# A change to a kernel

A Trainium2 kernel in raw Bass. Each change is traced through the code before it is run; then its result is given, and at the end why.

## The inputs

From the reference program:

~~~python
kernel_name = 'mk_adaln_ffn_d1_seqx_r4_0e0580'
~~~

The reference program's inputs, by name, type and shape:

~~~text
x: float32 [128, 64, 512]
cond_1024: float32 [128, 256]
L0_cond_W3: float32 [256, 512]
L0_cond_b3: float32 [512]
L0_cond_W2: float32 [512, 512]
L0_cond_b2: float32 [512]
L0_ffn_gate_w: float32 [64, 512]
L0_ffn_w_gate: float32 [64, 512, 352]
L0_ffn_w_up: float32 [64, 512, 352]
L0_ffn_w_down: float32 [64, 352, 512]
L0_ffn_sw_gate: float32 [512, 704]
L0_ffn_sw_up: float32 [512, 704]
L0_ffn_sw_down: float32 [704, 512]
~~~

## The kernel

This version passes the check below. Parts that the changes do not touch are left out, as marked.

~~~python
import concourse.bass as bass
from concourse import mybir
from contextlib import ExitStack
F32 = mybir.dt.float32
F32R = mybir.dt.float32r
I32 = mybir.dt.int32
ALU = mybir.AluOpType
ACT = mybir.ActivationFunctionType
AX = mybir.AxisListType.X
P = 128
TOPK = 6
CAP = 64
EXP_UNDERFLOW = -87.3365447
TAKEN = 5.0
SENTINEL = 1.0
def adaln_moe_ffn_kernel(nc, x, cond, W3, b3, W2, b2, gate_w, w_gate, w_up, w_down,
                         sw_gate, sw_up, sw_down, out):
    B, N, D = x.shape
    T = B * N
    Q = cond.shape[1]
    E, _, I = w_gate.shape
    IS = sw_gate.shape[1]
    CH = 512
    NCH = T // CH
    J = CH // P
    KC = D // P
    QC = Q // P
    BPT = P // N
    BPC = CH // N
    NT = IS // P
    TAIL = IS - NT * P
    KT = NT + 1
    GT = 2 * NT + 1
    ROW = D + E
    IT = -(-I // P)
    ITAIL = I - (IT - 1) * P
    NP = E // 2
    NR = CAP // 8
    ND = NCH // 2
    PPC = NP // ND
    assert P == 2 * CAP and N == CAP and TAIL == P // 2 and B == P and E == 64 and NP == PPC * ND and PPC == 4
    xf = x.rearrange("b n d -> (b n) d")
    of = out
    table = nc.dram_tensor("table", [T + CAP, ROW], F32, kind="Internal").ap()
    hT = nc.dram_tensor("hT", [ND, P, KC * CH], F32, kind="Internal").ap()
    def chunk_of(v):
        return 2 * v + 1 if v < ND else 2 * (v - ND)
    ctx = ExitStack()
    with ctx:
        arena_bytes = 207 * 1024 + 512
        ctx.enter_context(nc.sbuf_tensor("arena", [P, arena_bytes // 4], F32))
        base = nc.sbuf_base - arena_bytes
        class Place:
            def __init__(self, at):
                self.at = at
            def __call__(self, name, shape, dt=F32):
                n = 4
                for s in shape[1:]:
                    n *= s
                t = nc.alloc_sbuf_tensor_at(name, shape, dt, offset=self.at)
                self.at += -(-n // 32) * 32
                assert self.at <= base + arena_bytes, (name, self.at - base)
                return t
        def sem(name):
            return ctx.enter_context(nc.semaphore(name))
# ... lines 66 to 77 left out
        outst = keep("outst", [P, 2, D])
# ... lines 79 to 150 left out
        bank = [ctx.enter_context(nc.psum_tensor(f"bank{i}", [P, 512], F32)) for i in range(8)]
        class Sems:
# ... lines 153 to 200 left out
            down_taken = sem("down_taken")
# ... lines 202 to 212 left out
            edown_filled = sem("edown_filled")
            y_ready = sem("y_ready")
            x_kept = sem("x_kept")
            added = sem("added")
        s = Sems
        stage_loaded = [sem(f"stage_loaded{n}") for n in range(3)]
        x_loaded = [sem(f"x_loaded{n}") for n in range(2)]
        scores_stored = [sem(f"scores_stored{n}") for n in range(2)]
        xr_loaded = [sem(f"xr_loaded{n}") for n in range(2)]
        out_stored = [sem(f"out_stored{n}") for n in range(2)]
        gathered = [sem(f"gathered{n}") for n in range(3)]
        gate_in = [[sem(f"gate_in{n}_{e}") for e in range(2)] for n in range(2)]
        up_in = [[sem(f"up_in{n}_{e}") for e in range(2)] for n in range(2)]
        down_in = [sem(f"down_in{e}") for e in range(2)]
        def wait(eng, semaphore, value):
            if value > 0:
                eng.wait_ge(semaphore, value)
# ... lines 230 to 233 left out
        def stage_view(n, k, w):
            return stage[n % 3][:, 0:k * w].rearrange("p (k w) -> p k w", k=k)
        pieces = [([(w2v, stage_view(0, KC, D))], [(w2h[:, :, :], w2l[:, :, :], stage_view(0, KC, D))])]
        for src, at in ((sgv, 0), (suv, 1)):
# ... lines 238 to 253 left out
        SPLITS = splits_before[len(pieces)]
        assert (GT + J) % 3 == 0
        def xm_tile(t, j):
            return t[:, :, j * P:(j + 1) * P]
        def xm_place(n, j):
            return (prod if n % 2 == 1 and j >= 2 else xm)[:, j % 2, :]
        def logits_bank(n):
            return bank[3] if n % 2 == 0 else bank[6]
        def sums_after(p):
            return 2 * (p + 1) + 2 * min((p + 1) // PPC, ND - 1)
        def down_place(v, j):
            return outst2[:, j % 2, :] if v >= ND and j >= 2 else outst[:, j % 2, :]
        MERGE_STEPS = 1 + 2 * NR
        ROUTE_STEPS = 6
        LAST = NCH - 1
        block = ctx.enter_context(nc.Block())
        @block.sync
        def _(sp):
            def load_x(n):
                if n >= 2:
                    sp.wait_ge(s.xt_filled, J * (n - 1))
                sp.dma_start(x32[:, n % 2, :, :],
                             xf[n * CH:(n + 1) * CH, :].rearrange("(j p) d -> p j d", p=P)).then_inc(x_loaded[n % 2], 16)
            def keep_x(n):
                sp.dma_start(of[n * CH:(n + 1) * CH, :].rearrange("(p r) d -> p (r d)", p=P),
                             xf[n * CH:(n + 1) * CH, :].rearrange("(p r) d -> p (r d)", p=P)).then_inc(s.x_kept, 16)
            def store_hT(u):
                sp.wait_ge(s.cond_taken, KC * (2 * u + 1))
                sp.dma_start(hT[u], h32[:, :, :].rearrange("p k t -> p (k t)")).then_inc(s.hT_stored, 16)
            def load_hT(u):
                sp.wait_ge(s.hT_stored, 16 * (u + 1))
                if u == 0:
                    sp.wait_ge(s.rows_filled, KC * NCH)
                sp.wait_ge(s.hh_ready, KC * (NCH + u))
                sp.wait_ge(s.hl_ready, KC * (NCH + u))
                sp.dma_start(h32[:, :, :].rearrange("p k t -> p (k t)"), hT[u]).then_inc(s.h_loaded, 16)
            def store_rows(n):
                sp.wait_ge(s.rows_taken, KC * (n + 1))
                sp.dma_start(table[n * CH:(n + 1) * CH, 0:D].rearrange("(j p) r -> p j r", p=P),
                             hrow[:, :, :]).then_inc(s.rows_stored, 16)
            def store_scores(n):
                sp.wait_ge(s.scores_ready, n + 1)
                sp.dma_start(table[n * CH:(n + 1) * CH, D:ROW].rearrange("(j p) r -> p j r", p=P),
                             sc[:, n % 2, :, :]).then_inc(scores_stored[n % 2], 16)
            def load_xr(v, j):
                wait(sp, out_stored[j % 2], 16 * (2 * v + j // 2))
                if v == 0 and j < 2:
                    sp.wait_ge(s.stage_split_l, SPLITS)
                at = chunk_of(v) * CH + j * P
                sp.dma_start(outst[:, j % 2, :], xf[at:at + P, :]).then_inc(xr_loaded[j % 2], 16)
            def store_out(v, j):
                sp.wait_ge(s.down_taken, J * v + j + 1)
                at = chunk_of(v) * CH + j * P
                sp.dma_start(of[at:at + P, :], outst[:, j % 2, :]).then_inc(out_stored[j % 2], 16)
            gv = w_gate.rearrange("e (p kc) n -> e p (kc n)", kc=KC)
            uv = w_up.rearrange("e (p kc) n -> e p (kc n)", kc=KC)
            def load_gate(p):
                wait(sp, s.egate_filled, p - 1)
                for e in range(2):
                    sp.dma_start(wg[p % 2][e][:, :], gv[p + NP * e]).then_inc(gate_in[p % 2][e], 16)
            def load_up(p):
                wait(sp, s.eup_filled, p - 1)
                for e in range(2):
                    sp.dma_start(wu[p % 2][e][:, :], uv[p + NP * e]).then_inc(up_in[p % 2][e], 16)
            def load_down(p):
                wait(sp, s.edown_filled, p)
                for e in range(2):
                    src = w_down[p + NP * e]
                    sp.dma_start(wd[e][:, 0:IT - 1, :],
                                 src[0:(IT - 1) * P, :].rearrange("(i p) d -> p i d", p=P)).then_inc(down_in[e], 16)
                    sp.dma_start(wd[e][0:ITAIL, IT - 1, :], src[(IT - 1) * P:I, :]).then_inc(down_in[e], 16)
# ... lines 325 to 330 left out
            def load_piece(n):
                if n >= 3:
                    sp.wait_ge(s.stage_split_l, splits_before[n - 2])
                for src, dst in pieces[n][0]:
                    sp.dma_start(dst, src).then_inc(stage_loaded[n % 3], 16)
# ... lines 336 to 341 left out
            sp.dma_start(table[T:T + CAP, :], zrows[:, 0:ROW]).then_inc(s.pads_stored, 16)
            sp.dma_start(of[T:T + CAP, :], zrows[:, 0:D]).then_inc(s.pads_stored, 16)
            load_piece(3)
            load_piece(4)
# ... lines 346 to 378 left out
            load_hT(0)
            sp.wait_ge(s.cond_filled, KC * NCH)
            load_gate(0)
            load_up(0)
            sp.wait_ge(s.logits_filled, NCH)
            load_gate(1)
            load_up(1)
            sp.wait_ge(s.rows_stored, 16 * NCH)
            for n in range(2):
                sp.wait_ge(scores_stored[n], 16 * ND)
            load_down(0)
            v = ND - 1
            store_out(v, 0)
            load_xr(v, 2)
            store_out(v, 1)
            load_xr(v, 3)
            store_out(v, 2)
            store_out(v, 3)
            for p in range(NP):
                if p > 0:
                    load_down(p)
                if p + 2 < NP:
                    load_gate(p + 2)
                    load_up(p + 2)
                if p % PPC == 1 and p // PPC + 1 < ND:
                    load_hT(p // PPC + 1)
            for q in range(2):
                sp.wait_ge(out_stored[q], 32 * ND)
            sp.wait_ge(s.x_kept, 16 * ND)
            sp.wait_ge(s.pads_stored, 32)
            sp.wait_ge(s.added, 16 * (2 * NP + 2 * ND))
        @block.gpsimd
        def _(pool):
            nc.gpsimd.memset(ident[:, :], 0.0).then_inc(s.consts_ident, 1)
            pool.wait_ge(s.consts_ident, 1)
            nc.gpsimd.affine_select(out=ident[:, :], in_=ident[:, :], compare_op=ALU.not_equal, fill=1.0, base=0,
                                    pattern=[[-1, P]], channel_multiplier=1).then_inc(s.consts_ident, 1)
            nc.gpsimd.iota(tokrank[:, :], pattern=[[-P, T // P]], base=T, channel_multiplier=-1,
                           allow_small_or_imprecise_dtypes=True).then_inc(s.slotno_ready, 1)
            nc.gpsimd.iota(slot_no[:, :], pattern=[[0, 2], [1, CAP]], base=0, channel_multiplier=0,
                           allow_small_or_imprecise_dtypes=True).then_inc(s.slotno_ready, 1)
            for n, (_, parts) in enumerate(pieces):
                for k, (h_part, l_part, src) in enumerate(parts):
                    pool.wait_ge(s.stage_split_h, splits_before[n] + k + 1)
                    nc.gpsimd.tensor_tensor(l_part, src, h_part.bitcast(F32),
                                            ALU.subtract).then_inc(s.stage_split_l, 1)
            def gather(p):
                wait(pool, s.y_ready, p - 2)
                nc.gpsimd.indirect_dma_start(
                    out=hg[p % 3][:, :], out_offset=None, in_=table,
                    in_offset=bass.IndirectOffsetOnAxis(ap=idx_pair[:, p:p + 1], axis=0)).then_inc(gathered[p % 3], 16)
            def after_sums(count):
                wait(pool, s.added, 16 * count)
            def scatter(p):
                for e, idx in ((0, idx_pair[0:CAP, p:p + 1]), (1, idx_hi[:, p:p + 1])):
                    pool.wait_ge(s.y_ready, p + 1)
                    after_sums(sums_after(p) - 2 + e)
                    nc.gpsimd.indirect_dma_start(
                        out=of, out_offset=bass.IndirectOffsetOnAxis(ap=idx, axis=0),
                        in_=ysc[p % 3][e * CAP:(e + 1) * CAP, :], in_offset=None,
                        compute_op=ALU.add).then_inc(s.added, 16)
            def add_out(v, half):
                pool.wait_ge(s.down_taken, J * v + 2 * half + 2)
                after_sums(sums_after(PPC * (v - ND) + PPC - 2 if v < 2 * ND - 1 else NP - 1))
                at = chunk_of(v) * CH + 2 * half * P
                nc.gpsimd.dma_start(of[at:at + 2 * P, :].rearrange("(j p) d -> p j d", p=P),
                                    (outst2 if half else outst)[:, :, :],
                                    accum_op=ALU.add).then_inc(s.added, 16)
            pool.wait_ge(s.slots_ready, 1)
            pool.wait_ge(s.rows_stored, 16 * NCH)
            for n in range(2):
                pool.wait_ge(scores_stored[n], 16 * ND)
            pool.wait_ge(s.pads_stored, 32)
            pool.wait_ge(s.xt_filled, J * NCH)
            for p in range(3):
                gather(p)
            for q in range(2):
                pool.wait_ge(out_stored[q], 32 * ND)
            pool.wait_ge(s.x_kept, 16 * ND)
            for p in range(NP):
                pool.wait_ge(s.y_ready, p + 1)
                if p + 3 < NP:
                    gather(p + 3)
                scatter(p)
                if (p % PPC == PPC - 2 and p < NP - 2) or p == NP - 1:
                    for half in range(2):
                        add_out(ND + p // PPC, half)
            pool.wait_ge(s.added, 16 * (2 * NP + 2 * ND))
        @block.scalar
        def _(act):
            def copy(o, i):
                return nc.scalar.activation(o, i, ACT.Copy)
            def split_xm(n, j):
                if j == 0:
                    wait(act, s.cond_filled, KC * n)
                act.wait_ge(s.xm_ready, J * n + j + 1)
                copy(xm_tile(xmh, j), xm_place(n, j).rearrange("p (k t) -> p k t", k=KC)).then_inc(s.xmh_ready, 1)
            def take_cond(n, oc):
# ... lines 477 to 479 left out
                if oc == 0:
                    wait(act, s.lraw_filled, n)
                    wait(act, s.gu_filled, GT * (n // 2))
                    wait(act, s.hT_stored, 16 * ((n + 1) // 2))
                nc.scalar.activation(h32[:, oc, :], bank[5 + oc % 2][:, :], ACT.Relu,
# ... lines 485 to 487 left out
            def take_rows(n, oc):
                if oc == 0:
                    wait(act, s.rows_stored, 16 * n)
                act.wait_ge(s.rows_filled, KC * n + oc + 1)
                copy(hrow[:, :, oc * P:(oc + 1) * P],
                     bank[7][:, :].rearrange("p (j f) -> p j f", j=J)).then_inc(s.rows_taken, 1)
            def take_lraw(n):
                act.wait_ge(s.lraw_filled, n + 1)
                wait(act, s.logits_filled, n)
                copy(lsb[:, :], bank[5][:, :]).then_inc(s.lraw_taken, 1)
            def exp_scores(n):
                act.wait_ge(s.z_ready, n + 1)
                wait(act, s.scores_ready, n)
                nc.scalar.activation(ez[:, :, :], z[:, :, :], ACT.Exp).then_inc(s.exp_ready, 1)
            def silu(v, i):
                t = min(2 * i, GT - 1)
                act.wait_ge(s.gu_filled, GT * v + t + 1)
                wait(act, s.al_ready, KT * v + i - 1)
                m = TAIL if i == NT else P
                nc.scalar.activation(prod[0:m, i % 2, :], bank[t % 3][0:m, :], ACT.Silu).then_inc(s.silu_ready, 1)
            def split_a(v, i):
                if i == 0:
                    wait(act, s.down_filled, J * v)
                    if v == 0:
                        act.wait_ge(s.stage_split_l, SPLITS)
                act.wait_ge(s.prod_ready, KT * v + i + 1)
                m = TAIL if i == NT else P
                copy(ah[0:m, i, :], prod[0:m, i % 2, :]).then_inc(s.ah_ready, 1)
            def split_piece(n):
                act.wait_ge(stage_loaded[n % 3], 16 * loads_before[n])
                for h_part, _, src in pieces[n][1]:
                    copy(h_part, src).then_inc(s.stage_split_h, 1)
# ... lines 520 to 602 left out
            for i in range(ND):
                body(i)
            def split_h(u):
                act.wait_ge(s.h_loaded, 16 * (u + 1))
                act.wait_ge(s.gu_filled, GT * (ND + u))
                for k in range(KC):
                    copy(hh[:, k, :], h32[:, k, :]).then_inc(s.hh_ready, 1)
            def take_rowsT(p):
                if p < NP:
                    act.wait_ge(s.rowsT_filled, p + 1)
                    copy(hgt[:, :, :], bank[5][:, :].rearrange("p (k t) -> p k t", k=KC)).then_inc(s.rowsT_ready, 1)
            def silu_expert(p):
                act.wait_ge(s.egate_filled, p + 1)
                wait(act, s.eact_ready, p)
                nc.scalar.activation(esilu[:, :], bank[3][:, 0:I], ACT.Silu).then_inc(s.esilu_ready, 1)
            def unit(u):
                v, p = ND + u, PPC * u
                silu(v, 0)
                split_a(v, 0)
                if u == 0:
                    take_rowsT(0)
                silu(v, 1)
                silu_expert(p)
                split_a(v, 1)
                silu(v, 2)
                take_rowsT(p + 1)
                split_a(v, 2)
                silu(v, 3)
                silu_expert(p + 1)
                split_a(v, 3)
                silu(v, 4)
                take_rowsT(p + 2)
                split_a(v, 4)
                silu(v, 5)
                split_a(v, 5)
                silu_expert(p + 2)
                take_rowsT(p + 3)
                split_h(u + 1)
                silu_expert(p + 3)
                take_rowsT(p + 4)
            def last_unit():
                v, p = 2 * ND - 1, NP - PPC
                silu(v, 0)
                split_a(v, 0)
                silu_expert(p)
                silu(v, 1)
                take_rowsT(p + 1)
                split_a(v, 1)
                silu(v, 2)
                silu_expert(p + 1)
                split_a(v, 2)
                take_rowsT(p + 2)
                silu(v, 3)
                silu_expert(p + 2)
                split_a(v, 3)
                take_rowsT(p + 3)
                silu(v, 4)
                split_a(v, 4)
                silu_expert(p + 3)
                silu(v, 5)
                split_a(v, 5)
            split_h(0)
            for u in range(ND - 1):
                unit(u)
            last_unit()
        @block.vector
        def _(dve):
            def lower(o, full, high):
                return nc.vector.tensor_tensor(o, full, high.bitcast(F32), ALU.subtract)
            def take_xt(n, j):
                def xt(q):
                    return bank[3 + q][:, :].rearrange("p (k b t) -> p k b t", k=KC, b=BPT)
                def xm4(q):
                    return xm_place(n, j + q).rearrange("p (k b t) -> p k b t", k=KC, b=BPT)
                def of_batches(t, q):
                    at = n * BPC + (j + q) * BPT
                    return t[:, :, at:at + BPT]
                def spread(t):
                    return t.unsqueeze(3).to_broadcast([P, KC, BPT, N])
# ... lines 682 to 690 left out
                for q in range(2):
# ... lines 692 to 694 left out
                    if n % 2 == 0:
                        wait(dve, s.xml_ready, J * (n - (1 if j < 2 else 0)) + q + 1)
                    elif j < 2:
                        dve.wait_ge(s.xml_ready, J * (n - 1) + q + 3)
# ... lines 699 to 706 left out
            def split_xm(n, j):
                dve.wait_ge(s.xmh_ready, J * n + j + 1)
                lower(xm_tile(xml, j), xm_place(n, j).rearrange("p (k t) -> p k t", k=KC),
                      xm_tile(xmh, j)).then_inc(s.xml_ready, 1)
            def split_h(n, oc):
                dve.wait_ge(s.hh_ready, KC * n + oc + 1)
                lower(hl[:, oc, :], h32[:, oc, :], hh[:, oc, :]).then_inc(s.hl_ready, 1)
            def product(v, i):
                t = min(2 * i + 1, GT - 1)
                dve.wait_ge(s.gu_filled, GT * v + t + 1)
                dve.wait_ge(s.silu_ready, KT * v + i + 1)
                m, up0 = (TAIL, TAIL) if i == NT else (P, 0)
                nc.vector.tensor_tensor(prod[0:m, i % 2, :], bank[t % 3][up0:up0 + m, :], prod[0:m, i % 2, :],
                                        ALU.mult).then_inc(s.prod_ready, 1)
            def split_a(v, i):
                dve.wait_ge(s.ah_ready, KT * v + i + 1)
                if i < NT:
                    lower(al[:, i, :], prod[:, i % 2, :], ah[:, i, :]).then_inc(s.al_ready, 1)
                else:
                    lower(ah[TAIL:P, NT, :], prod[0:TAIL, i % 2, :], ah[0:TAIL, NT, :]).then_inc(s.al_ready, 1)
            def take_down(v, j):
                dve.wait_ge(s.down_filled, J * v + j + 1)
                if v < ND:
                    dve.wait_ge(xr_loaded[j % 2], 16 * (2 * v + j // 2 + 1))
                    nc.vector.tensor_tensor(outst[:, j % 2, :], bank[(GT + j) % 3][:, :], outst[:, j % 2, :],
                                            ALU.add).then_inc(s.down_taken, 1)
                else:
                    u = v - ND
                    if u > 0:
                        dve.wait_ge(s.added, 16 * (sums_after(PPC * (u - 1) + PPC - 2) + 2))
                    elif j < 2:
                        dve.wait_ge(out_stored[j % 2], 32 * ND)
                    nc.vector.tensor_copy(down_place(v, j), bank[(GT + j) % 3][:, :]).then_inc(s.down_taken, 1)
            step = [0]
            def link(op):
                step[0] += 1
                op.then_inc(s.route_step, 1)
                dve.wait_ge(s.route_step, step[0])
# ... lines 745 to 765 left out
            def score(n):
                dve.wait_ge(s.exp_ready, n + 1)
                link(nc.vector.reduce_sum(ssum[:, :], ez[:, :, :], AX))
                link(nc.vector.reciprocal(rsum[:, :], ssum[:, :]))
                wait(dve, scores_stored[n % 2], 16 * (n // 2))
                nc.vector.tensor_tensor(sc[:, n % 2, :, :], ez[:, :, :],
                                        rsum[:, :].unsqueeze(2).to_broadcast([P, J, E]),
                                        ALU.mult).then_inc(s.scores_ready, 1)
            def take_ranksT(i):
                dve.wait_ge(s.ranksT_filled, i + 1)
                wait(dve, s.merge_step, MERGE_STEPS * i)
                nc.vector.tensor_copy(cand[:, CAP:CAP + CH], bank[7][:, :]).then_inc(s.merge_step, 1)
            def merge(i, r):
                eight = first[:, 8 * r:8 * r + 8]
# ... lines 780 to 786 left out
            def merges(i, rounds):
                for r in rounds:
                    merge(i, r)
# ... lines 790 to 880 left out
            def combine():
                done = [0]
                def then(op):
                    done[0] += 1
                    op.then_inc(s.final_step, 1)
                    dve.wait_ge(s.final_step, done[0])
                dve.wait_ge(s.merge_step, MERGE_STEPS * ND)
                nc.vector.tensor_copy(both[:, 0:CAP], first[0:E, :])
# ... lines 889 to 894 left out
            def slot_ranks():
                done = [0]
                def then(op):
                    done[0] += 1
                    op.then_inc(s.rank_step, 1)
                    dve.wait_ge(s.rank_step, done[0])
                for half in range(2):
                    op = nc.vector.tensor_copy(firstp[:, half * CAP:(half + 1) * CAP], final[half * NP:(half + 1) * NP, :])
                then(op)
                then(nc.vector.scalar_tensor_tensor(out=slotp[:, :], in0=firstp[:, :], scalar=0.0, in1=slot_no[:, :],
                                                    op0=ALU.is_equal, op1=ALU.mult))
                nc.vector.tensor_tensor(slotp[:, :], slotp[:, :], firstp[:, :], ALU.subtract).then_inc(s.rank_step, 1)
            def slot_rows():
                dve.wait_ge(s.slots_filled, 1)
                nc.vector.tensor_scalar(idx_pair[:, :], bank[5][:, 0:NP], float(T), None, ALU.add)
                nc.vector.tensor_scalar(idx_hi[:, :], bank[5][0:CAP, NP:2 * NP], float(T), None,
                                        ALU.add).then_inc(s.slots_ready, 1)
# ... lines 912 to 937 left out
            for i in range(ND):
                body(i)
            def product_expert(p):
                dve.wait_ge(s.esilu_ready, p + 1)
                dve.wait_ge(s.eup_filled, p + 1)
                wait(dve, s.eactT_filled, p)
                nc.vector.tensor_tensor(eact[:, :], bank[4][:, 0:I], esilu[:, :], ALU.mult).then_inc(s.eact_ready, 1)
            def take_eactT(p):
                dve.wait_ge(s.eactT_filled, p + 1)
                wait(dve, s.edown_filled, p)
                nc.vector.tensor_copy(eactT[:, 0:IT - 1, :],
                                      bank[7][:, 0:(IT - 1) * P].rearrange("p (i t) -> p i t", t=P))
                nc.vector.tensor_copy(eactT[0:ITAIL, IT - 1, :],
                                      bank[7][0:ITAIL, (IT - 1) * P:IT * P]).then_inc(s.eactT_ready, 1)
            def scale_y(p):
                if p < 0:
                    return
                dve.wait_ge(s.edown_filled, p + 1)
                if p >= 3:
                    dve.wait_ge(s.added, 16 * sums_after(p - 3))
                for e in range(2):
                    rows = slice(e * CAP, (e + 1) * CAP)
                    at = D + e * NP + p
                    op = nc.vector.tensor_scalar(ysc[p % 3][rows, :], bank[6][rows, :],
                                                 hg[p % 3][rows, at:at + 1], None, ALU.mult)
                op.then_inc(s.y_ready, 1)
            def unit(u):
                v, p = ND + u, PPC * u
                product(v, 0)
                split_a(v, 0)
                scale_y(p - 1)
                product_expert(p)
                product(v, 1)
                split_a(v, 1)
                take_eactT(p)
                product(v, 2)
                split_a(v, 2)
                scale_y(p)
                product_expert(p + 1)
                product(v, 3)
                split_a(v, 3)
                take_eactT(p + 1)
                product(v, 4)
                product(v, 5)
                split_a(v, 4)
                split_a(v, 5)
                scale_y(p + 1)
                product_expert(p + 2)
                take_down(v, 0)
                take_eactT(p + 2)
                for k in range(KC):
                    split_h(NCH + u + 1, k)
                take_down(v, 1)
                take_down(v, 2)
                scale_y(p + 2)
                product_expert(p + 3)
                take_down(v, 3)
                take_eactT(p + 3)
            def last_unit():
                v, p = 2 * ND - 1, NP - PPC
                product(v, 0)
                split_a(v, 0)
                scale_y(p - 1)
                product_expert(p)
                take_eactT(p)
                product(v, 1)
                split_a(v, 1)
                scale_y(p)
                product_expert(p + 1)
                product(v, 2)
                take_eactT(p + 1)
                split_a(v, 2)
                scale_y(p + 1)
                product_expert(p + 2)
                product(v, 3)
                take_eactT(p + 2)
                split_a(v, 3)
                product(v, 4)
                split_a(v, 4)
                scale_y(p + 2)
                product_expert(p + 3)
                product(v, 5)
                split_a(v, 5)
                take_eactT(p + 3)
                take_down(v, 0)
                scale_y(p + 3)
                for j in range(1, J):
                    take_down(v, j)
            for u in range(ND - 1):
                unit(u)
            last_unit()
        @block.tensor
        def _(pe):
            def three(o, st_h, st_l, mv_h, mv_l, first_mm, last_mm):
                nc.tensor.matmul(o, st_h, mv_h, start=first_mm, stop=False)
                nc.tensor.matmul(o, st_h, mv_l, start=False, stop=False)
                return nc.tensor.matmul(o, st_l, mv_h, start=False, stop=last_mm)
            def transpose_x(n, j):
                if j == 0:
# ... lines 1037 to 1043 left out
            def cond_tile(n, oc):
# ... lines 1045 to 1048 left out
                if oc == 1:
                    wait(pe, s.z_ready, n if n % 2 == 0 else n - 1)
                wait(pe, s.cond_taken, KC * n + oc - 1)
                for k in range(KC):
# ... lines 1053 to 1077 left out
            def logits(n):
# ... lines 1079 to 1086 left out
                op.then_inc(s.logits_filled, 1)
            def gu_tile(v, t):
                if t == 0:
                    h = KC * (2 * v + 2) if v < ND else KC * (NCH + v - ND + 1)
                    pe.wait_ge(s.hh_ready, h)
                    pe.wait_ge(s.hl_ready, h)
                if t < 3:
                    wait(pe, s.down_taken, J * (v - 1) + t + 2 if v > 0 else 0)
                else:
                    u = t - 3
                    if u % 2 == 0:
                        pe.wait_ge(s.silu_ready, KT * v + u // 2 + 1)
                    else:
                        pe.wait_ge(s.prod_ready, KT * v + u // 2 + 1)
                for k in range(KC):
                    op = three(bank[t % 3][:, :], gu[:, t, 0, k, :], gu[:, t, 1, k, :], hh[:, k, :], hl[:, k, :],
                               k == 0, k == KC - 1)
                op.then_inc(s.gu_filled, 1)
            def ranksT(i):
# ... lines 1106 to 1113 left out
                op.then_inc(s.ranksT_filled, 1)
            def down_tile(v, j):
                if j == 0 and v == 0:
                    pe.wait_ge(s.stage_split_l, SPLITS)
                if j == 3:
                    pe.wait_ge(s.down_taken, J * v + 1)
                o = bank[(GT + j) % 3][:, :]
                t = slice(j * P, (j + 1) * P)
                for k in range(NT):
                    if j == 0:
                        pe.wait_ge(s.al_ready, KT * v + k + 1)
                        if k == 0:
                            pe.wait_ge(s.silu_ready, KT * v + NT)
                    three(o, ah[:, k, t], al[:, k, t], sdh[:, k, :], sdl[:, k, :], k == 0, False)
                if j == 0:
                    pe.wait_ge(s.al_ready, KT * (v + 1))
                nc.tensor.matmul(o, ah[:, NT, t], sdh[:, NT, :], start=False, stop=False)
                op = nc.tensor.matmul(o, ah[:, NT, t], sdl[:, NT, :], start=False, stop=True)
                op.then_inc(s.down_filled, 1)
# ... lines 1133 to 1215 left out
            for i in range(ND):
                body(i)
            def rowsT(p):
                if p >= NP:
                    return
                pe.wait_ge(gathered[p % 3], 16 * (p // 3 + 1))
                wait(pe, s.rowsT_ready, p)
                v = hg[p % 3][:, 0:D].rearrange("t (p k) -> t k p", k=KC)
                for k in range(KC):
                    op = nc.tensor.transpose(bank[5][:, k * P:(k + 1) * P], v[:, k, :], ident[:, :])
                op.then_inc(s.rowsT_filled, 1)
            def expert_gate_up(p):
# ... lines 1228 to 1230 left out
                if p == 0:
                    pe.wait_ge(s.z_ready, NCH)
                    pe.wait_ge(s.xm_ready, J * NCH)
                for w, o, came, free, filled in ((wg, bank[3], gate_in, s.esilu_ready, s.egate_filled),
                                                 (wu, bank[4], up_in, s.eact_ready, s.eup_filled)):
# ... lines 1236 to 1244 left out
            def actT(p):
                pe.wait_ge(s.eact_ready, p + 1)
                wait(pe, s.eactT_ready, p)
                for it in range(IT):
                    m = ITAIL if it == IT - 1 else P
                    op = nc.tensor.transpose(bank[7][0:m, it * P:(it + 1) * P], eact[:, it * P:it * P + m], ident[:, :])
                op.then_inc(s.eactT_filled, 1)
            def expert_down(p):
                if p < 0:
                    return
                pe.wait_ge(s.eactT_ready, p + 1)
                wait(pe, s.y_ready, p)
                for e in range(2):
                    pe.wait_ge(down_in[e], 32 * (p + 1))
                for it in range(IT):
                    m = ITAIL if it == IT - 1 else P
                    for e in range(2):
                        half = slice(e * CAP, (e + 1) * CAP)
                        op = nc.tensor.matmul(bank[6][half, :], eactT[0:m, it, half], wd[e][0:m, it, :],
                                              start=(it == 0), stop=(it == IT - 1))
                op.then_inc(s.edown_filled, 1)
            def experts(p):
                expert_down(p - 1)
                expert_gate_up(p)
            def turn(p):
                actT(p)
                rowsT(p + 1)
            def unit(u):
                v, p = ND + u, PPC * u
                gu_tile(v, 0)
                gu_tile(v, 1)
                if u == 0:
                    rowsT(0)
                gu_tile(v, 2)
                experts(p)
                gu_tile(v, 3)
                gu_tile(v, 4)
                turn(p)
                gu_tile(v, 5)
                gu_tile(v, 6)
                experts(p + 1)
                gu_tile(v, 7)
                gu_tile(v, 8)
                turn(p + 1)
                gu_tile(v, 9)
                gu_tile(v, 10)
                experts(p + 2)
                down_tile(v, 0)
                turn(p + 2)
                down_tile(v, 1)
                down_tile(v, 2)
                experts(p + 3)
                down_tile(v, 3)
                turn(p + 3)
            def last_unit():
                v, p = 2 * ND - 1, NP - PPC
                gu_tile(v, 0)
                gu_tile(v, 1)
                experts(p)
                gu_tile(v, 2)
                turn(p)
                gu_tile(v, 3)
                gu_tile(v, 4)
                experts(p + 1)
                gu_tile(v, 5)
                turn(p + 1)
                gu_tile(v, 6)
                experts(p + 2)
                gu_tile(v, 7)
                turn(p + 2)
                gu_tile(v, 8)
                gu_tile(v, 9)
                experts(p + 3)
                gu_tile(v, 10)
                turn(p + 3)
                down_tile(v, 0)
                experts(NP)
                for j in range(1, J):
                    down_tile(v, j)
            v = ND - 1
            down_tile(v, 0)
            down_tile(v, 1)
            down_tile(v, 2)
            pe.wait_ge(s.rank_step, 3)
            nc.tensor.transpose(bank[5][:, 0:NP], slotp[:, :], ident[0:NP, 0:NP])
            nc.tensor.transpose(bank[5][0:CAP, NP:2 * NP], slotp[:, CAP:P],
                                ident[0:NP, 0:NP]).then_inc(s.slots_filled, 1)
            down_tile(v, 3)
            pe.wait_ge(s.slots_ready, 1)
            for u in range(ND - 1):
                unit(u)
            last_unit()
_INS = ['x', 'cond_1024', 'L0_cond_W3', 'L0_cond_b3', 'L0_cond_W2', 'L0_cond_b2', 'L0_ffn_gate_w',
        'L0_ffn_w_gate', 'L0_ffn_w_up', 'L0_ffn_w_down', 'L0_ffn_sw_gate', 'L0_ffn_sw_up', 'L0_ffn_sw_down']
def kernel(**inputs):
    import numpy as _np
    import concourse.bacc as _bacc
    from concourse import mybir as _mybir
    from concourse.bass_utils import run_bass_kernel_spmd as _run
    nc = _bacc.Bacc("TRN2", target_bir_lowering=False, num_devices=1)
    arrays, args = {}, []
    for name in _INS:
        a = _np.ascontiguousarray(inputs[name])
        arrays[f"in_{name}_dram"] = a
        args.append(nc.dram_tensor(f"in_{name}_dram", a.shape, _mybir.dt.from_np(a.dtype), kind="ExternalInput").ap())
    b, n, d = inputs['x'].shape
    args.append(nc.dram_tensor("out_0_dram", (b * n + CAP, d), _mybir.dt.float32, kind="ExternalOutput").ap())
    adaln_moe_ffn_kernel(nc, *args)
    r = _run(nc, [arrays], core_ids=[0])
    return r.results[0]["out_0_dram"][:b * n].reshape(b, n, d)
~~~

## The check

Each version is built for the chip and then run in the instruction-level simulator with its race detector on. The run must end, and the outputs must be finite and agree with the reference within bounds. A version can fail by a data race, a semaphore race, a deadlock, NaN or inf, wrong values, a read of memory that it has not written, or a refusal by the build. The simulator fills memory that was never written with NaN and refuses most reads of bytes that still belong to an earlier tile.

## Change 1, to the kernel above

~~~diff
--- before.py
+++ after.py
@@ -38,6 +38,7 @@
     NR = CAP // 8
     ND = NCH // 2
     PPC = NP // ND
+    GU_SHARE, FIRST_EXPERTS, EXPERTS_APART = 12 / 17, 2.0, 2.6
     assert P == 2 * CAP and N == CAP and TAIL == P // 2 and B == P and E == 64 and NP == PPC * ND and PPC == 4
     xf = x.rearrange("b n d -> (b n) d")
     of = out
@@ -259,8 +260,30 @@
             return (prod if n % 2 == 1 and j >= 2 else xm)[:, j % 2, :]
         def logits_bank(n):
             return bank[3] if n % 2 == 0 else bank[6]
-        def sums_after(p):
-            return 2 * (p + 1) + 2 * min((p + 1) // PPC, ND - 1)
+        def second_stage():
+            done, p, turned = 0.0, 0, 0
+            for v in range(ND, 2 * ND):
+                for n in range(GT + J):
+                    yield ("gate_up", v, n) if n < GT else ("down", v, n - GT)
+                    done += GU_SHARE if n < GT else 1.0
+                    if v == ND and n == 1:
+                        yield "rows", 0, 0
+                    if p <= NP and done >= FIRST_EXPERTS + p * EXPERTS_APART:
+                        yield "experts", p, 0
+                        p += 1
+                    elif turned < p and turned < NP and done >= FIRST_EXPERTS + (turned + 0.5) * EXPERTS_APART:
+                        yield "turn", turned, 0
+                        turned += 1
+            assert p == NP + 1 and turned == NP
+        sums, after_scatter, after_add = 0, {}, {}
+        for kind, n, j in second_stage():
+            if kind == "experts" and n > 0:
+                sums += 2
+                after_scatter[n - 1] = sums
+            if kind == "down" and n < 2 * ND - 1 and j % 2 == 1:
+                sums += 1
+                after_add[n, j // 2] = sums
+        SUMS = sums
         def down_place(v, j):
             return outst2[:, j % 2, :] if v >= ND and j >= 2 else outst[:, j % 2, :]
         MERGE_STEPS = 1 + 2 * NR
@@ -394,19 +417,27 @@
             load_xr(v, 3)
             store_out(v, 2)
             store_out(v, 3)
-            for p in range(NP):
-                if p > 0:
-                    load_down(p)
-                if p + 2 < NP:
-                    load_gate(p + 2)
-                    load_up(p + 2)
-                if p % PPC == 1 and p // PPC + 1 < ND:
-                    load_hT(p // PPC + 1)
+            for kind, n, j in second_stage():
+                if kind == "gate_up" and j == 1 and n + 1 < 2 * ND:
+                    load_hT(n + 1 - ND)
+                if kind == "experts" and 0 < n < NP:
+                    load_down(n)
+                if kind == "experts" and n + 2 < NP:
+                    load_gate(n + 2)
+                    load_up(n + 2)
+            sp.wait_ge(s.added, 16 * SUMS)
+            at = chunk_of(2 * ND - 1) * CH
+            for j in range(J):
+                rows = of[at + j * P:at + (j + 1) * P, :]
+                sp.dma_start(down_place(2 * ND - 1, j), rows).then_inc(xr_loaded[j % 2], 16)
+            for j in range(J):
+                rows = of[at + j * P:at + (j + 1) * P, :]
+                sp.wait_ge(s.down_taken, J * (2 * ND - 1) + j + 1)
+                sp.dma_start(rows, down_place(2 * ND - 1, j)).then_inc(out_stored[j % 2], 16)
             for q in range(2):
-                sp.wait_ge(out_stored[q], 32 * ND)
+                sp.wait_ge(out_stored[q], 32 * (ND + 1))
             sp.wait_ge(s.x_kept, 16 * ND)
             sp.wait_ge(s.pads_stored, 32)
-            sp.wait_ge(s.added, 16 * (2 * NP + 2 * ND))
         @block.gpsimd
         def _(pool):
             nc.gpsimd.memset(ident[:, :], 0.0).then_inc(s.consts_ident, 1)
@@ -427,19 +458,17 @@
                 nc.gpsimd.indirect_dma_start(
                     out=hg[p % 3][:, :], out_offset=None, in_=table,
                     in_offset=bass.IndirectOffsetOnAxis(ap=idx_pair[:, p:p + 1], axis=0)).then_inc(gathered[p % 3], 16)
-            def after_sums(count):
-                wait(pool, s.added, 16 * count)
             def scatter(p):
+                pool.wait_ge(s.y_ready, p + 1)
                 for e, idx in ((0, idx_pair[0:CAP, p:p + 1]), (1, idx_hi[:, p:p + 1])):
-                    pool.wait_ge(s.y_ready, p + 1)
-                    after_sums(sums_after(p) - 2 + e)
+                    wait(pool, s.added, 16 * (after_scatter[p] - 2 + e))
                     nc.gpsimd.indirect_dma_start(
                         out=of, out_offset=bass.IndirectOffsetOnAxis(ap=idx, axis=0),
                         in_=ysc[p % 3][e * CAP:(e + 1) * CAP, :], in_offset=None,
                         compute_op=ALU.add).then_inc(s.added, 16)
             def add_out(v, half):
                 pool.wait_ge(s.down_taken, J * v + 2 * half + 2)
-                after_sums(sums_after(PPC * (v - ND) + PPC - 2 if v < 2 * ND - 1 else NP - 1))
+                pool.wait_ge(s.added, 16 * (after_add[v, half] - 1))
                 at = chunk_of(v) * CH + 2 * half * P
                 nc.gpsimd.dma_start(of[at:at + 2 * P, :].rearrange("(j p) d -> p j d", p=P),
                                     (outst2 if half else outst)[:, :, :],
@@ -455,15 +484,15 @@
             for q in range(2):
                 pool.wait_ge(out_stored[q], 32 * ND)
             pool.wait_ge(s.x_kept, 16 * ND)
-            for p in range(NP):
-                pool.wait_ge(s.y_ready, p + 1)
-                if p + 3 < NP:
-                    gather(p + 3)
-                scatter(p)
-                if (p % PPC == PPC - 2 and p < NP - 2) or p == NP - 1:
-                    for half in range(2):
-                        add_out(ND + p // PPC, half)
-            pool.wait_ge(s.added, 16 * (2 * NP + 2 * ND))
+            for kind, n, j in second_stage():
+                if kind == "experts" and n > 0:
+                    pool.wait_ge(s.y_ready, n)
+                    if n + 2 < NP:
+                        gather(n + 2)
+                    scatter(n - 1)
+                if kind == "down" and (n, j // 2) in after_add and j % 2 == 1:
+                    add_out(n, j // 2)
+            pool.wait_ge(s.added, 16 * SUMS)
         @block.scalar
         def _(act):
             def copy(o, i):
@@ -615,56 +644,21 @@
                 act.wait_ge(s.egate_filled, p + 1)
                 wait(act, s.eact_ready, p)
                 nc.scalar.activation(esilu[:, :], bank[3][:, 0:I], ACT.Silu).then_inc(s.esilu_ready, 1)
-            def unit(u):
-                v, p = ND + u, PPC * u
-                silu(v, 0)
-                split_a(v, 0)
-                if u == 0:
+            split_h(0)
+            for kind, n, j in second_stage():
+                if kind == "gate_up":
+                    if j % 2 == 0:
+                        silu(n, j // 2)
+                    if j % 2 == 1 or j == GT - 1:
+                        split_a(n, j // 2)
+                    if j == GT - 1 and n + 1 < 2 * ND:
+                        split_h(n + 1 - ND)
+                if kind == "rows":
                     take_rowsT(0)
-                silu(v, 1)
-                silu_expert(p)
-                split_a(v, 1)
-                silu(v, 2)
-                take_rowsT(p + 1)
-                split_a(v, 2)
-                silu(v, 3)
-                silu_expert(p + 1)
-                split_a(v, 3)
-                silu(v, 4)
-                take_rowsT(p + 2)
-                split_a(v, 4)
-                silu(v, 5)
-                split_a(v, 5)
-                silu_expert(p + 2)
-                take_rowsT(p + 3)
-                split_h(u + 1)
-                silu_expert(p + 3)
-                take_rowsT(p + 4)
-            def last_unit():
-                v, p = 2 * ND - 1, NP - PPC
-                silu(v, 0)
-                split_a(v, 0)
-                silu_expert(p)
-                silu(v, 1)
-                take_rowsT(p + 1)
-                split_a(v, 1)
-                silu(v, 2)
-                silu_expert(p + 1)
-                split_a(v, 2)
-                take_rowsT(p + 2)
-                silu(v, 3)
-                silu_expert(p + 2)
-                split_a(v, 3)
-                take_rowsT(p + 3)
-                silu(v, 4)
-                split_a(v, 4)
-                silu_expert(p + 3)
-                silu(v, 5)
-                split_a(v, 5)
-            split_h(0)
-            for u in range(ND - 1):
-                unit(u)
-            last_unit()
+                if kind == "experts" and n < NP:
+                    silu_expert(n)
+                if kind == "turn":
+                    take_rowsT(n + 1)
         @block.vector
         def _(dve):
             def lower(o, full, high):
@@ -726,14 +720,13 @@
                     lower(ah[TAIL:P, NT, :], prod[0:TAIL, i % 2, :], ah[0:TAIL, NT, :]).then_inc(s.al_ready, 1)
             def take_down(v, j):
                 dve.wait_ge(s.down_filled, J * v + j + 1)
-                if v < ND:
-                    dve.wait_ge(xr_loaded[j % 2], 16 * (2 * v + j // 2 + 1))
-                    nc.vector.tensor_tensor(outst[:, j % 2, :], bank[(GT + j) % 3][:, :], outst[:, j % 2, :],
+                if v < ND or v == 2 * ND - 1:
+                    dve.wait_ge(xr_loaded[j % 2], 16 * (2 * min(v, ND) + j // 2 + 1))
+                    nc.vector.tensor_tensor(down_place(v, j), bank[(GT + j) % 3][:, :], down_place(v, j),
                                             ALU.add).then_inc(s.down_taken, 1)
                 else:
-                    u = v - ND
-                    if u > 0:
-                        dve.wait_ge(s.added, 16 * (sums_after(PPC * (u - 1) + PPC - 2) + 2))
+                    if v > ND:
+                        dve.wait_ge(s.added, 16 * after_add[v - 1, j // 2])
                     elif j < 2:
                         dve.wait_ge(out_stored[j % 2], 32 * ND)
                     nc.vector.tensor_copy(down_place(v, j), bank[(GT + j) % 3][:, :]).then_inc(s.down_taken, 1)
@@ -954,78 +947,28 @@
                     return
                 dve.wait_ge(s.edown_filled, p + 1)
                 if p >= 3:
-                    dve.wait_ge(s.added, 16 * sums_after(p - 3))
+                    dve.wait_ge(s.added, 16 * after_scatter[p - 3])
                 for e in range(2):
                     rows = slice(e * CAP, (e + 1) * CAP)
                     at = D + e * NP + p
                     op = nc.vector.tensor_scalar(ysc[p % 3][rows, :], bank[6][rows, :],
                                                  hg[p % 3][rows, at:at + 1], None, ALU.mult)
                 op.then_inc(s.y_ready, 1)
-            def unit(u):
-                v, p = ND + u, PPC * u
-                product(v, 0)
-                split_a(v, 0)
-                scale_y(p - 1)
-                product_expert(p)
-                product(v, 1)
-                split_a(v, 1)
-                take_eactT(p)
-                product(v, 2)
-                split_a(v, 2)
-                scale_y(p)
-                product_expert(p + 1)
-                product(v, 3)
-                split_a(v, 3)
-                take_eactT(p + 1)
-                product(v, 4)
-                product(v, 5)
-                split_a(v, 4)
-                split_a(v, 5)
-                scale_y(p + 1)
-                product_expert(p + 2)
-                take_down(v, 0)
-                take_eactT(p + 2)
-                for k in range(KC):
-                    split_h(NCH + u + 1, k)
-                take_down(v, 1)
-                take_down(v, 2)
-                scale_y(p + 2)
-                product_expert(p + 3)
-                take_down(v, 3)
-                take_eactT(p + 3)
-            def last_unit():
-                v, p = 2 * ND - 1, NP - PPC
-                product(v, 0)
-                split_a(v, 0)
-                scale_y(p - 1)
-                product_expert(p)
-                take_eactT(p)
-                product(v, 1)
-                split_a(v, 1)
-                scale_y(p)
-                product_expert(p + 1)
-                product(v, 2)
-                take_eactT(p + 1)
-                split_a(v, 2)
-                scale_y(p + 1)
-                product_expert(p + 2)
-                product(v, 3)
-                take_eactT(p + 2)
-                split_a(v, 3)
-                product(v, 4)
-                split_a(v, 4)
-                scale_y(p + 2)
-                product_expert(p + 3)
-                product(v, 5)
-                split_a(v, 5)
-                take_eactT(p + 3)
-                take_down(v, 0)
-                scale_y(p + 3)
-                for j in range(1, J):
-                    take_down(v, j)
-            for u in range(ND - 1):
-                unit(u)
-            last_unit()
+            for kind, n, j in second_stage():
+                if kind == "gate_up" and (j % 2 == 1 or j == GT - 1):
+                    product(n, j // 2)
+                    split_a(n, j // 2)
+                    if j == GT - 1 and n + 1 < 2 * ND:
+                        for k in range(KC):
+                            split_h(NCH + n + 1 - ND, k)
+                if kind == "experts":
+                    scale_y(n - 1)
+                    if n < NP:
+                        product_expert(n)
+                if kind == "turn":
+                    take_eactT(n)
+                if kind == "down":
+                    take_down(n, j)
         @block.tensor
         def _(pe):
             def three(o, st_h, st_l, mv_h, mv_l, first_mm, last_mm):
@@ -1269,58 +1212,6 @@
             def turn(p):
                 actT(p)
                 rowsT(p + 1)
-            def unit(u):
-                v, p = ND + u, PPC * u
-                gu_tile(v, 0)
-                gu_tile(v, 1)
-                if u == 0:
-                    rowsT(0)
-                gu_tile(v, 2)
-                experts(p)
-                gu_tile(v, 3)
-                gu_tile(v, 4)
-                turn(p)
-                gu_tile(v, 5)
-                gu_tile(v, 6)
-                experts(p + 1)
-                gu_tile(v, 7)
-                gu_tile(v, 8)
-                turn(p + 1)
-                gu_tile(v, 9)
-                gu_tile(v, 10)
-                experts(p + 2)
-                down_tile(v, 0)
-                turn(p + 2)
-                down_tile(v, 1)
-                down_tile(v, 2)
-                experts(p + 3)
-                down_tile(v, 3)
-                turn(p + 3)
-            def last_unit():
-                v, p = 2 * ND - 1, NP - PPC
-                gu_tile(v, 0)
-                gu_tile(v, 1)
-                experts(p)
-                gu_tile(v, 2)
-                turn(p)
-                gu_tile(v, 3)
-                gu_tile(v, 4)
-                experts(p + 1)
-                gu_tile(v, 5)
-                turn(p + 1)
-                gu_tile(v, 6)
-                experts(p + 2)
-                gu_tile(v, 7)
-                turn(p + 2)
-                gu_tile(v, 8)
-                gu_tile(v, 9)
-                experts(p + 3)
-                gu_tile(v, 10)
-                turn(p + 3)
-                down_tile(v, 0)
-                experts(NP)
-                for j in range(1, J):
-                    down_tile(v, j)
             v = ND - 1
             down_tile(v, 0)
             down_tile(v, 1)
@@ -1331,9 +1222,17 @@
                                 ident[0:NP, 0:NP]).then_inc(s.slots_filled, 1)
             down_tile(v, 3)
             pe.wait_ge(s.slots_ready, 1)
-            for u in range(ND - 1):
-                unit(u)
-            last_unit()
+            for kind, n, j in second_stage():
+                if kind == "gate_up":
+                    gu_tile(n, j)
+                if kind == "down":
+                    down_tile(n, j)
+                if kind == "rows":
+                    rowsT(0)
+                if kind == "experts":
+                    experts(n)
+                if kind == "turn":
+                    turn(n)
 _INS = ['x', 'cond_1024', 'L0_cond_W3', 'L0_cond_b3', 'L0_cond_W2', 'L0_cond_b2', 'L0_ffn_gate_w',
         'L0_ffn_w_gate', 'L0_ffn_w_up', 'L0_ffn_w_down', 'L0_ffn_sw_gate', 'L0_ffn_sw_up', 'L0_ffn_sw_down']
 def kernel(**inputs):
~~~

### Trace

1. Hunks in order.
 - Constants `GU_SHARE, FIRST_EXPERTS, EXPERTS_APART`: host numbers.
 - `second_stage()`, `after_scatter`, `after_add`, `SUMS`: replace `sums_after`; they fix the counts for `added`.
 - SP: loads of `wd`, `wg`, `wu`, `h32` follow the generator. After `added` reaches `16 * SUMS`, four loads of `of` into `outst`/`outst2` on `xr_loaded`, then four stores on `out_stored`.
 - Pool: `gather`, `scatter`, `add_out` in generator order; the last chunk's `add_out` goes away.
 - Act, DVE, PE: `unit`/`last_unit` replaced by generator loops; banks 0-7, `prod`, `ah`, `al`, `hh`, `hl` keep their roles.
 - `take_down`: for `v == 2 * ND - 1` it adds the bank to `down_place` after a wait on `xr_loaded`. `scale_y` waits on `after_scatter`.

2. Constants. E=64 gives NP=32, and PPC=4 gives ND=8 and NCH=16. J=4. The removed schedule ran gate/up tiles 0 to 10, so GT=11, NT=5, KT=6. KC is 4 from D=512 (bank 5 holds KC·128 columns).

3. Does the generator satisfy its assert? One v advances `done` by 11·12/17+4 = 11.765, so eight reach 94.12. The last `experts` (p=32) needs 2+32·2.6 = 85.2. The last turn (31) needs 83.9. The last v starts at 82.35, so experts(32) falls after its gate/up tile 4 (82.35+3.53=85.88). Steps are at most 1.0 and thresholds lie 1.3 apart, so experts(p), turn(p), experts(p+1) alternate strictly. First trips: after n=1 "rows", after n=2 (2.118) experts(0). The assert holds.

4. Do the sums agree with Pool's order? Both loops count 2 per `experts` with n>0 and 1 per odd `down` with n<15: SUMS = 64+14 = 78. `after_scatter[0]` is 2, so the first scatter wait is for 0 and is skipped by `wait`; the second waits 16. Every `add_out` waits `16 * (after_add[v, half] - 1)`. Each increment of `added` is therefore issued only after all earlier ones have arrived, and no two are in flight. `gather(n + 2)` equals the old `gather(p + 3)`, after `y_ready` n. This semaphore stays single-file.

5. Can the gate/up chain stall? Tile t≥3 waits for the reader of tile t-3: even by `silu_ready`, odd by `prod_ready`, and those calls sit at earlier items. Act at item 10 does `silu(n, 5)`, then `split_a(n, 5)`; DVE does `product(n, 5)`, then `split_a(n, 5)`. `silu(v, 5)` waits `al_ready` KT·v+4, so `prod[:, 1]` from i=3 is finished with. `down_tile(v, 0)` waits for `al_ready` KT·(v+1), supplied at item 10. Tiles 0, 1, 2 of the next v wait for down_taken of j=1, 2, 3, whose banks (12, 13, 14 mod 3) are 0, 1, 2. No item waits on a later one.

6. Can `split_h` at item 10 stall? Act waits `h_loaded` 16·(u+1) and `gu_filled` GT·(n+1). SP issues `load_hT` at item (n, 1), requiring hh and hl of the current chunk, already made. For n=8 it needs KC·17; Act's `split_h(0)` stands before the loop, and DVE's counterpart lies in left-out lines, as DVE's old loop also began with `NCH + 1`. SP's preceding items need only PE's `experts(n)`. The wait set is acyclic, and `hl` is rewritten only after `hh_ready`, hence after every gate/up matmul of the chunk.

7. Expert chain, middle trip p=10. `turn(9)` fills eactT and the transposed rows; `experts(10)` runs `expert_down(9)` after `eactT_ready` 10, `y_ready` 9, `down_in` 320. DVE's `scale_y(9)` then waits `edown_filled` 10 and the sum after scatter(6), which Pool did at experts(7). `load_down(10)` waits `edown_filled` 10 before overwriting `wd`. `hgt` is rewritten after rowsT(11) is filled, issued behind `expert_gate_up(10)`; the Trainium skill states that matmuls start and complete in program order. At n=32 SP loads nothing, Act skips, and `experts(NP)` was called before too; its guard lies in left-out lines. This chain closes.

8. `outst` reuse through v=14. `take_down(v, j)` for v>8 waits `after_add[v - 1, j // 2]`, the completed add that read that half. For v=8, j<2 waits `out_stored` 256. Pool's add for (v-1, half) precedes the down items of v in every engine. Closed by `dve.wait_ge(s.added, 16 * after_add[v - 1, j // 2])`.

9. Tail, memory side. SP waits 16·78, so all scatters and add_outs have landed and finished reading outst and outst2. `chunk_of(15)` is 14; its rows of `of` hold `x` plus every scattered term, since Pool waited for `x_kept` first. Source and destination are written and free. The stores wait `down_taken` 60+j+1, and the final wait 32·9 = 288 per parity equals 256 plus two stores of 16, so that wait counts everything.

10. Tail, semaphore side. SP issues
 `for j in range(J): ... sp.dma_start(down_place(2 * ND - 1, j), rows).then_inc(xr_loaded[j % 2], 16)`
 with no wait inside. Earlier `load_xr` gave 2 loads per parity per v over 8 v: each `xr_loaded` stands at 256. Now j=0 and j=2 both add 16 to `xr_loaded[0]`, and j=1 and j=3 both to `xr_loaded[1]`. DVE waits `16 * (2 * min(v, ND) + j // 2 + 1)`: 272 for j=0, 288 for j=2.
 Is 272 proof that load j=0 has landed? Load j=2 goes to `outst2[:, 0, :]` and is in flight together with load j=0. A mixture of both loads' engine completions can bring 256 to 272. DVE then reads `outst[:, 0, :]` with j=0 still landing.

11. Could something serialise the two loads? The first-stage `load_xr(v, j)` has `wait(sp, out_stored[j % 2], ...)` before each load, so a parity never had two in flight; this loop has no such line. Issue on one queue is no substitute: the Trainium skill says completion is not FIFO per issuing engine, and that two in-flight DMAs sharing one semaphore let the earlier threshold pass early. `down_in`, by contrast, takes two DMAs but is awaited only at the total, 32·(p+1). DVE's `down_filled` wait might delay the read in practice, but it orders PE with DVE, not load j=0 with load j=2. The ambiguity is in the program itself.

12. Does the end close otherwise? `down_tile(15, 3)` waits `down_taken` 61, from DVE's j=0, which awaits PE's `down_tile(15, 0)` and SP's loads; SP awaits `added`, whose last terms (scatter 31, add_out of v=14) precede the last down tiles. No hang is found.

13. Weighing. The schedule, banks and `added` counts close. The fault is the wait for 272 on each `xr_loaded`, which increments of two unordered DMAs can meet. It does not depend on values and is in the code on every schedule; the possible stale read of `outst` follows from the same wait. The forecast is a semaphore race on `xr_loaded` in the last chunk; the remaining doubt is whether the detector treats one SP queue's loads as ordered.

Verdict before the run: it fails with a semaphore race (chance of passing: 8 in 100).

### Result

The version failed with a semaphore race.

~~~text
SemaphoreRace: DVE (I-5565) waits for semaphore $171 xr_loaded0 >= 272, which can be met by SP (I-779) (incremented it to 272) and also by SP (I-781) (incremented it to 288): on hardware the wait may pass after either.
~~~

## Trying a fix

Step 10 found this fault: `$171 xr_loaded0 >= 272` is DVE's wait (I-5565) for tail load j=0, and SP's I-779 and I-781 are loads j=0 and j=2. SP must see 272 before issuing j=2; parity 1 needs the same before j=3.

~~~diff
--- before.py
+++ after.py
@@ -430,4 +430,6 @@
             for j in range(J):
                 rows = of[at + j * P:at + (j + 1) * P, :]
+                if j >= 2:
+                    sp.wait_ge(xr_loaded[j % 2], 16 * (2 * ND + 1))
                 sp.dma_start(down_place(2 * ND - 1, j), rows).then_inc(xr_loaded[j % 2], 16)
             for j in range(J):
~~~

Each parity stands at 256 before the tail, so only load j or its full completion reaches 272; the increment to 288 is then ordered after the one that DVE counts. SP waits only for its own issued loads, so no cycle arises. The two stores per parity on `out_stored` are awaited only at their total, 288. The main risk is a second fault hidden behind this one, in the rebuilt schedule or its left-out waits; the traced counts make that unlikely. Chance of passing: 88 in 100.

The patched version passed the check.

The run confirms the cure: before load j=2 or j=3, SP waits for 272 on that parity, so the earlier load has landed before its partner can raise the count. Load j=0 can no longer overlap j=2 or j=3, nor load j=1 j=3; load j=1 may still be in flight with j=2. A semaphore per load, raised in SP's loop and awaited in `take_down`, would keep all four in flight together. The wait for parity 1 was not tested alone, and the patched version was not run on a chip.

## Why change 1 failed

The rule is the Trainium skill's: a threshold on a semaphore shared by two in-flight DMAs can pass before the first has landed. In the first stage `load_xr` waited on `out_stored`, which follows DVE's use of the earlier load of that parity; the new tail loop has no wait between its loads. On a chip the output could be wrong: `take_down` may add to a stale `outst`.

The trace in hindsight. The forecast was right, by the right cause. Steps 10 and 11 decided it and hold. Step 13's doubt is settled: the detector does not take these two loads' increments of `xr_loaded0` on SP's queue as ordered. Steps 6 and 7 rested partly on left-out lines (DVE's first `split_h`, the guard in `expert_gate_up`), and step 9 on the left-out calls of `keep_x`. The patched version keeps the whole new schedule, with `EXPERTS_APART` at 2.6, and passes, so no second fault was hidden behind the first in this check.

To carry over. When code issues several DMAs with no wait between them, check whether two in flight share a semaphore that is awaited at an intermediate count; give each its own semaphore, await only the total, or wait for the earlier DMA before issuing the later one.
